# A change to a kernel

A Trainium2 kernel in raw Bass. Each change is traced through the code before it is run; then its result is given, and at the end why.

## The inputs

From the reference program:

~~~python
kernel_name = 'mk_decoder_postln_d2_seqx_r4_80c7e3'
~~~

The reference program's inputs, by name, type and shape:

~~~text
x: float32 [8, 256, 256]
ctx_1024: float32 [8, 120, 256]
L0_attn_kernel: float32 [3, 16, 256, 64]
L0_attn_WO: float32 [1, 1024, 256]
L0_xattn_Wq: float32 [256, 256]
L0_xattn_bq: float32 [256]
L0_xattn_Wk: float32 [256, 256]
L0_xattn_bk: float32 [256]
L0_xattn_Wv: float32 [256, 256]
L0_xattn_bv: float32 [256]
L0_xattn_Wo: float32 [256, 256]
L0_xattn_bo: float32 [256]
L0_ffn_w_gate: float32 [1024, 256]
L0_ffn_w_up: float32 [1024, 256]
L0_ffn_w_down: float32 [256, 1024]
L1_attn_ln1_g: float32 [256]
L1_attn_ln1_b: float32 [256]
L1_attn_ln2_g: float32 [256]
L1_attn_ln2_b: float32 [256]
L1_attn_Wq: float32 [256, 256]
L1_attn_bq: float32 [256]
L1_attn_Wk: float32 [256, 256]
L1_attn_bk: float32 [256]
L1_attn_Wv: float32 [256, 256]
L1_attn_bv: float32 [256]
L1_attn_Wi: float32 [256, 1]
L1_attn_bi: float32 [1]
L1_attn_Wf: float32 [256, 1]
L1_attn_bf: float32 [1]
L1_attn_Wo: float32 [256, 256]
L1_attn_bo: float32 [256]
L1_attn_W1: float32 [256, 768]
L1_attn_b1: float32 [768]
L1_attn_W2: float32 [768, 256]
L1_attn_b2: float32 [256]
L1_xattn_Wq: float32 [256, 256]
L1_xattn_bq: float32 [256]
L1_xattn_Wk1: float32 [256, 256]
L1_xattn_bk1: float32 [256]
L1_xattn_Wk2: float32 [256, 256]
L1_xattn_bk2: float32 [256]
L1_xattn_Wv1: float32 [256, 256]
L1_xattn_bv1: float32 [256]
L1_xattn_Wv2: float32 [256, 256]
L1_xattn_bv2: float32 [256]
L1_xattn_Wo: float32 [256, 256]
L1_xattn_bo: float32 [256]
L1_xattn_g0: float32 [256]
L1_xattn_beta0: float32 [256]
L1_xattn_g1: float32 [256]
L1_xattn_beta1: float32 [256]
L1_ffn_cn_w1: float32 [256, 256]
L1_ffn_cn_b1: float32 [256]
L1_ffn_cn_w2: float32 [256, 128]
L1_ffn_cn_b2: float32 [128]
L1_ffn_cn_w3: float32 [128, 64]
L1_ffn_cn_b3: float32 [64]
L1_ffn_cn_w4: float32 [64, 1]
L1_ffn_cn_b4: float32 [1]
L1_ffn_gc_w1: float32 [256, 128]
L1_ffn_gc_b1: float32 [128]
L1_ffn_gc_w2: float32 [128, 64]
L1_ffn_gc_b2: float32 [64]
L1_ffn_gc_w3: float32 [64, 1]
L1_ffn_gc_b3: float32 [1]
L1_ffn_adaptive_range: float32 [1]
~~~

## The kernel

This version passes the check below. Parts that the changes do not touch are left out, as marked.

~~~python
from contextlib import ExitStack
import concourse.bass as bass
from concourse import mybir
ALU = mybir.AluOpType
ACT = mybir.ActivationFunctionType
AX = mybir.AxisListType
F32 = mybir.dt.float32
BF16 = mybir.dt.bfloat16
P = 128
EPS = 1e-5
MAGIC = 12582912.0
COL_NAMES = ["L0_xattn_bq", "L0_xattn_bk", "L1_attn_ln1_g", "L1_attn_ln1_b", "L1_attn_ln2_g",
# ... lines 13 to 19 left out
    def __init__(self, sem, per, before=0, stride=1):
        self.sem, self.per, self.before, self.stride = sem, per, before, stride
    def at(self, it, k):
        return it * self.per + self.before + self.stride * (k - 1) + 1
def first_pass(it):
    return isinstance(it, int) and it == 0
def decoder(nc, I, out):
    x = I["x"]
    B, S, D = x.shape
# ... lines 29 to 32 left out
    NB = 2
# ... lines 34 to 48 left out
    with ExitStack() as es:
        def sb(name, shape, dt=F32):
            return es.enter_context(nc.sbuf_tensor(name, shape, dt))
        def signal(name, per=1):
            return Signal(es.enter_context(nc.semaphore(name)), per)
        def signals(name, steps, each=1):
            sem = es.enter_context(nc.semaphore(name))
            return {n: Signal(sem, each * len(steps), each * i) for i, n in enumerate(steps)}
        def signal_rounds(name, steps, rounds=1):
            sem = es.enter_context(nc.semaphore(name))
            return [Signal(sem, rounds * len(steps), i, len(steps)) for i in range(len(steps))]
        PS = es.enter_context(nc.psum_tensor("PS", [P, 8, 512], F32))
        def bank(n):
            return PS[:, n, :]
        def bank16(n):
            return PS[:, n, :].bitcast(BF16)
        SCORE_X = (2, 0)
        TOKEN_X = (3, 6)
        ATTEND = (4, 5, 3, 6)
        SCORE_1 = (3, 4, 5, 6)
        MLP_OUT = (2, 1)
        QUERY_1 = (2, 0)
# ... lines 71 to 77 stand in the diff
        ident16 = sb("ident16", [P, P], BF16)
        upto = sb("upto", [P, S])
        ones = upto[:, P:2 * P]
        causal = sb("causal", [P, TS, S])
        head_mask = sb("head_mask", [P, HC])
        head_mask16 = sb("head_mask16", [P, HC])
        quarter_mask, quarter_mask16 = sb("quarter_mask", [P, HC // 2]), sb("quarter_mask16", [P, HC // 2])
        parity_mask16 = sb("parity_mask16", [P, 2])
        pair_ones = sb("pair_ones", [P, 2, 2 * DH])
        minus_half = sb("minus_half", [P, 2 * T])
        table_probe = sb("table_probe", [P, 1])
        dve_pause, pool_pause = sb("dve_pause", [P, TS]), sb("pool_pause", [P, 2])
        def view(room, first, parts, shape, dt=F32):
            n = 1
            for d in shape:
                n *= d
            words = n if dt == F32 else n // 2
            flat = room[0:parts, first:first + words]
            flat = flat if dt == F32 else flat.bitcast(dt)
            names = ["abcde"[i] for i in range(len(shape))]
# ... lines 98 to 105 left out
        wg16 = sb("wg16", [P, KD, F0], BF16)
# ... lines 107 to 143 left out
        xs = {"1": view(x1_room, 0, P, [T, D]), "2": view(x2_room, 0, P, [T, D])}
        xs["m"] = xs["z0"] = xs["z1"] = xs["1"]
        xs["4"] = xs["2"]
        xs["3"], xs["h"], xs["5"] = (view(r, 0, P, [T, D]) for r in (x3_room, xh_room, x5_room))
        y = xs["5"]
        res = sb("res", [P, T, D])
# ... lines 150 to 213 left out
        xb1 = xs["4"]
# ... lines 215 to 227 left out
        z1g = xs["z1"]
# ... lines 229 to 244 left out
        gth = sb("gth", [P, NB])
        base = sb("base", [P, NB])
        wn = {"gate": view(late, 0, P, [KD, F0]), "up": view(late, 2048, P, [KD, F0]), "down": view(late, 4096, P, [C0, D])}
        x_in, xt_in, opening = signal("x_in", 16), Signal(es.enter_context(nc.semaphore("xt_in")), 16 * NB, -16), signal("opening")
        ctx_in_s = signal("ctx_in", 16 * NB)
        got = {n: signal("got_" + n) for n in ("v0", "qk0", "o0", "x0", "ffn0", "ctx", "attn1", "x1", "ffn1",
                                               "cols", "rows")}
        out_sent = signal("out_sent", 16)
        filled = signal("filled")
        const_ready = signal("const_ready")
        zeroed = signal("zeroed")
        small_ready = signal("small_ready")
        w_summed = signal("w_summed")
        w_totalled = signal("w_totalled")
        w_scaled = signal("w_scaled")
        w_rounding = signal("w_rounding")
        w_rounded = signal("w_rounded")
        signs_done = signal("signs_done")
        TURNS = ("x1", "h", "m", "x4", "c0")
        turned, kept = signals("turned", TURNS, NB), signals("turn_kept", TURNS, NB)
# ... lines 265 to 275 stand in the diff
        v0_done, v0_kept = signal("v0_done", 2 * T), signal("v0_kept", 2 * T)
        q0_done, q0_kept = signal("q0_done", J), signal("q0_kept", J)
        k0_done, k0_kept = signal("k0_done", J), signal("k0_kept", J)
        U0 = J * NB
        s0_done, m0_done, p0_done = signal("s0_done", U0 * 2), signal("m0_done", U0 * 2), signal("p0_done", U0 * 2)
        i0_done, n0_done = signal("i0_done", U0), signal("n0_done", U0)
        t0_done = signal("t0_done", U0)
        t0_kept_v, t0_kept_a = signal("t0_kept_dve", U0), signal("t0_kept_act", U0)
        av0_done, o0_kept = signal("av0_done", U0), signal("o0_kept", J)
        y0_done = signal("y0_done", TS)
        kx_done, kx_kept, kxm_done = signal("kx_done"), signal("kx_kept"), signal("kxm_done", NB * KD)
        vx_done, vx_kept = signal("vx_done"), signal("vx_kept")
        k1_done, k1_kept, k1m_done = signal("k1_done", 2), signal("k1_kept", 2), signal("k1m_done", NB * KD)
        v1_done, v1_kept = signal("v1_done", 2), signal("v1_kept", 2)
        UX = NB * KD * TS
        qx_done, qx_kept = signal("qx_done", NB), signal("qx_kept", NB)
        sx_done, mx_done, dx_done, px_done = (signal(n, UX) for n in ("sx_done", "mx_done", "dx_done", "px_done"))
        tx_done, tx_kept = signal("tx_done", UX), signal("tx_kept", UX)
        avx_done, ix_done, ox_kept = (signal(n, NB * KD) for n in ("avx_done", "ix_done", "ox_kept"))
        xb_done, yx_done = signal("xb_done"), signal("yx_done", TS)
# ... lines 296 to 325 left out
        z0g_done = signal("z0g_done", NB)
# ... lines 327 to 334 left out
        hh1_kept = signal("hh1_kept", CB * KD)
# ... lines 336 to 374 left out
        def _(sp):
# ... lines 376 to 429 left out
        def _(pe):
# ... lines 431 to 439 left out
            def turn_sum3(it, b):
                pe.wait_ge(summed["3"].sem, summed["3"].at(it, b + 1))
                turn(it, "h", res, b)
# ... lines 443 to 457 left out
            def idle_products(count):
                for _ in range(count):
                    pe.matmul(bank(7), wg16[:, 0, 0:P], wg16[:, 0, 0:512], start=True, stop=True)
# ... lines 461 to 463 left out
            def values0(it, n):
                t, h = n // 2, n % 2
                if n == 0:
                    pe.wait_ge(xt_in.sem, xt_in.at(it, 16 * NB))
                    pe.wait_ge(vx_kept.sem, vx_kept.at(it - 1, 1))
                    if first_pass(it - 1):
                        pe.wait_ge(folded.sem, len(FOLDED))
                elif n > 1:
                    pe.wait_ge(v0_kept.sem, v0_kept.at(it, n))
                for k in range(KD):
                    mm = pe.matmul(bank(VALUE_FILL[n]), turned_x[:, k, t * P:(t + 1) * P],
                                   wv0[:, k, h * 512:(h + 1) * 512], start=(k == 0), stop=(k == KD - 1))
                mm.then_inc(v0_done.sem, 1)
# ... lines 477 to 485 left out
            def queries0(it, j):
                if j == 0:
                    pe.wait_ge(v0_kept.sem, v0_kept.at(it, 2 * T))
                else:
                    pe.wait_ge(q0_kept.sem, q0_kept.at(it, j))
                for k in range(KD):
                    mm = pe.matmul(bank(7), wq0[:, k, j * P:(j + 1) * P], turned_x[:, k, :],
                                   start=(k == 0), stop=(k == KD - 1))
                mm.then_inc(q0_done.sem, 1)
            def half_queries0(it, j, b):
                if b == 0:
                    pe.wait_ge(q0_kept.sem, q0_kept.at(it, j))
                for k in range(KD):
                    mm = pe.matmul(bank(7)[:, b * S:(b + 1) * S], wq0[:, k, j * P:(j + 1) * P],
                                   turned_x[:, k, b * S:(b + 1) * S], start=(k == 0), stop=(k == KD - 1))
                if b == NB - 1:
                    mm.then_inc(q0_done.sem, 1)
# ... lines 503 to 659 left out
            def scores_x(it, n):
                b, c, st = n // 4, n // 2 % 2, n % 2
                if n < 2:
                    pe.wait_ge(qx_kept.sem, qx_kept.at(it, n + 1))
                pe.wait_ge(kxm_done.sem, kxm_done.at(it, n // 2 + 1))
                if n > 1:
                    pe.wait_ge(dx_done.sem, dx_done.at(it, n - 1))
                for g in range(2):
                    rows = slice(64 * g, 64 * (g + 1))
                    mm = pe.matmul(bank(SCORE_X[n % 2] + g)[:, 0:4 * M], qx[rows, c, b * S + st * P:b * S + (st + 1) * P],
                                   kxm[rows, n // 2 % 2, :, :], start=True, stop=True)
                mm.then_inc(sx_done.sem, 1)
            def turn_x(it, n):
                pe.wait_ge(px_done.sem, px_done.at(it, n + 1))
                if n > 0:
                    pe.wait_ge(tx_kept.sem, tx_kept.at(it, n))
                else:
                    pe.wait_ge(qx_kept.sem, qx_kept.at(it, NB))
                for h in range(HC):
                    for g in range(2):
                        rows = slice(64 * g, 64 * (g + 1))
                        mm = pe.transpose(bank(4 + g)[0:M, h * 64:(h + 1) * 64], ex[rows, n % 2, h, :], ident[rows, rows])
                mm.then_inc(tx_done.sem, 1)
# ... lines 683 to 698 left out
            def out_x(it, b):
                pe.wait_ge(ox_kept.sem, ox_kept.at(it, KD * (b + 1)))
                pe.wait_ge(dx_done.sem, dx_done.at(it, UX - 1))
# ... lines 702 to 709 left out
            def gate(it, t):
# ... lines 711 to 713 left out
                for g in range(2):
                    for k in range(KD):
                        mm = pe.matmul(bank(4 + g), xqt[:, k, t * P:(t + 1) * P], wg16[:, k, g * 512:(g + 1) * 512],
# ... lines 717 to 813 left out
            def queries_1(it, b):
                pe.wait_ge(kept["x4"].sem, kept["x4"].at(it, b + 1))
                project_columns(c_w["Wq"], b, QUERY_1[b], turned_a).then_inc(q1_done.sem, 1)
# ... lines 817 to 840 left out
                                       start=(par == 0 and kv == 0), stop=(par == 1 and kv == 1))
                mm.then_inc(av1_done.sem, 1)
            def turn_back(it, b):
                pe.wait_ge(o1_kept.sem, o1_kept.at(it, KD * (b + 1)))
                for ts in range(TS):
                    for c in range(KD):
                        mm = pe.transpose(bank(BACK[b])[:, ts * D + c * P:ts * D + (c + 1) * P],
                                          o1[:, c, b * S + ts * P:b * S + (ts + 1) * P], ident[:, :])
                mm.then_inc(o1_turned.sem, 1)
            def out_1(it, b):
                pe.wait_ge(o1_kept.sem, o1_kept.at(it, KD * (b + 1)))
                project_batch(it, o1, c_w["Wo"], KD, b, OUT_1[b]).then_inc(y5_done.sem, 1)
            def net_1(it, b):
                pe.wait_ge(kept["c0"].sem, kept["c0"].at(it, b + 1))
                project_columns(n_w1, b, HIDDEN[b], turned_a).then_inc(hh1_done.sem, 1)
            def net_1_twisted(it, b):
                for c in range(KD):
                    for k in range(KD):
                        weight = n_w1[:, 0, c * P:(c + 1) * P] if k == 0 else n_w1m[:, c * P:(c + 1) * P]
                        mm = pe.matmul(bank(TWISTED[b])[:, c * S:(c + 1) * S], weight,
                                       turned_a[:, 1 - k, b * S:(b + 1) * S], start=(k == 0), stop=(k == KD - 1))
                mm.then_inc(hh1x_done.sem, 1)
            def net_2(it, r, b):
                for k in range(KD):
                    pe.wait_ge(hh1_kept.sem, hh1_kept.at(it, KD * (NB * r + b) + k + 1))
                    mm = pe.matmul(bank(3 + b)[:, 0:S], n_w2[:, k, :], h1[:, k, b * S:(b + 1) * S],
                                   start=(k == 0), stop=(k == KD - 1))
                mm.then_inc(hh2_done.sem, 1)
            def net_3(it, r, b):
                pe.wait_ge(hh2_kept.sem, hh2_kept.at(it, NB * r + b + 1))
                pe.matmul(bank(3 + b)[0:G3, S:2 * S], n_w3[:, :], h2[:, b * S:(b + 1) * S], start=True, stop=True
                          ).then_inc(hh3_done.sem, 1)
            def net_4(it, r, b):
                pe.wait_ge(hh3_kept.sem, hh3_kept.at(it, NB * r + b + 1))
                pe.matmul(bank(3 + b)[:, 0:S], n_w4_wide[:, :], h3[:, b * S:(b + 1) * S], start=True, stop=True
                          ).then_inc(tf_done.sem, 1)
            def global_net_1(it, b, then):
                pe.wait_ge(kept["c0"].sem, kept["c0"].at(it, b + 1))
                if then is not None:
                    pe.wait_ge(k0_kept.sem, k0_kept.at(then, 2))
                for k in range(KD):
                    mm = pe.matmul(bank(5)[:, b:b + 1], g_w1[:, k, :], gsum[:, k, b:b + 1], start=(k == 0), stop=(k == KD - 1))
                mm.then_inc(gg1_done.sem, 1)
            def global_net_2(it, b):
                pe.wait_ge(gg1_kept.sem, gg1_kept.at(it, b + 1))
                pe.matmul(bank(5)[0:G3, 2 + b:3 + b], g_w2[:, :], gh1[:, b:b + 1], start=True, stop=True).then_inc(gg2_done.sem, 1)
# ... lines 887 to 889 left out
            def coupled_ffn(it, then=None):
                for step in STEPS:
                    for b, r in step:
                        if r == 0:
                            pe.wait_ge(normed["5"].sem, normed["5"].at(it, b + 1))
                            turn(it, "c0", xs["5"], b)
                            if then is not None:
                                keys0(then, 3, b)
                            else:
                                idle_products(3)
# ... lines 900 to 902 left out
                    if step == STEPS[2]:
                        if then is not None:
                            both_keys0(then, 4)
                        else:
                            idle_products(7)
# ... lines 908 to 911 left out
                    if step == STEPS[-1] and then is None:
                        idle_products(8)
                    for b, r in step:
                        if step == STEPS[2] and r == 2:
                            if then is not None:
                                pe.wait_ge(k0_kept.sem, k0_kept.at(then, 5))
                            idle_products(3)
# ... lines 919 to 967 left out
                    out0(it, t, (J - 2, 0)[t % 2], J)
                    if first_pass(it) and t == 1:
                        fold_bias(3)
                if first_pass(it):
                    fold_mean(3)
            def cross0(it, then=None):
                turn_normed(it, "x1", xs["1"], 0)
                if then is not None:
                    values0(then, 0)
                else:
                    pe.wait_ge(vx_kept.sem, vx_kept.at(it, 1))
                    idle_products(2)
                queries_x(it, 0)
                if then is not None:
                    half_values0(then, 1, 0)
                turn_normed(it, "x1", xs["1"], 1)
                scores_x(it, 0)
                queries_x(it, 1)
                if then is not None:
                    half_values0(then, 1, 1)
# ... lines 988 to 1004 stand in the diff
                    values0(then, 6)
                else:
                    idle_products(6)
                out_x(it, 1)
                if then is not None:
                    half_values0(then, 7, 0)
                else:
                    idle_products(3)
            def ffn0(it, then=None):
                if first_pass(it):
                    pe.wait_ge(w_rounded.sem, 3)
                turn_quantized(it, 0)
                if then is not None:
                    half_values0(then, 7, 1)
                else:
                    idle_products(2)
                gate(it, 0)
                up(it, 0)
                context1(it, 0)
                gate(it, 1)
                if then is not None:
                    queries0(then, 0)
                else:
                    idle_products(4)
                turn_quantized(it, 1)
                up(it, 1)
# ... lines 1031 to 1051 stand in the diff
                if then is not None:
                    queries0(then, 3)
            def attn1(it, then=None):
                turn_sum3(it, 0)
                if then is None:
                    idle_products(2)
                turn_sum3(it, 1)
                gates(it, 0)
                values_m(it, 0)
                gates(it, 1)
                outputs_m(it, 0)
                values_m(it, 1)
                outputs_m(it, 1)
                decays(it)
                if then is not None:
                    queries0(then, 4)
                else:
                    idle_products(4)
                attend_m(it)
                for kv in range(2):
                    context1_values(it, kv)
                turn_normed(it, "m", xs["m"], 0)
                if then is not None:
                    queries0(then, 5)
                else:
                    idle_products(4)
                for u in range(C1):
                    if u == 2:
                        pe.wait_ge(v1_kept.sem, v1_kept.at(it, 2))
                        turn_normed(it, "m", xs["m"], 1)
                    mlp1(it, u)
                for b in range(NB):
                    mlp2(it, b)
            def cross1(it, then=None):
                turn_normed(it, "x4", xs["4"], 0)
                if then is not None:
                    half_queries0(then, 6, 0)
                else:
                    idle_products(3)
                queries_1(it, 0)
                if then is not None:
                    half_queries0(then, 6, 1)
                else:
                    idle_products(4)
# ... lines 1096 to 1116 stand in the diff
                    if n == GX // 2 * HC + 4:
                        turn_back(it, 0)
                    if n == GX // 2 * HC + 8:
                        out_1(it, 0)
                if then is not None:
                    both_keys0(then, 0)
                else:
                    idle_products(7)
                weigh_1(it, 2 * GX - 1)
                turn_back(it, 1)
                out_1(it, 1)
                if then is not None:
                    both_keys0(then, 1)
                    both_keys0(then, 2)
                else:
                    idle_products(18)
            def one_pass(it, last=None, then=None):
                attn0(it, last, then)
                cross0(it, then)
                ffn0(it, then)
# ... lines 1137 to 1153 left out
        def _(act):
# ... lines 1155 to 1173 left out
            def keep_q0(it, j):
                act.wait_ge(q0_done.sem, q0_done.at(it, j + 1))
                act.mul(q0[:, j, :], bank(7), W0).then_inc(q0_kept.sem, 1)
# ... lines 1177 to 1218 left out
            def cross0(it, then=None):
# ... lines 1220 to 1231 left out
                for n in range(UX):
                    if n + 1 < UX:
# ... lines 1234 to 1245 left out
            def ffn0(it, then=None):
# ... lines 1247 to 1260 left out
                                   scale=gate_scale[:, t:t + 1]).then_inc(silu_done.sem, 1)
                def hidden_of(t):
                    act.wait_ge(h_tmp.sem, h_tmp.at(it, t + 1))
                    if t > 1:
                        act.wait_ge(hq_turned.sem, hq_turned.at(it, t - 1))
                    act.activation(hq[:, t % 2, :], hid[:, t % 2, :], ACT.Identity, bias=minus_magic[:, 0:1]
                                   ).then_inc(h_q.sem, 1)
                keep_quantized(0)
                if then is not None:
                    keep_v0(then, 7)
                silu_of(0)
                context_keys(it, 0)
                silu_of(1)
                if then is not None:
                    keep_q0(then, 0)
                keep_quantized(1)
                hidden_of(0)
                silu_of(2)
                keep_hidden(0)
                hidden_of(1)
# ... lines 1281 to 1290 stand in the diff
                    keep_q0(then, 2)
                load_table(ACT.Exp)
                if then is not None:
                    keep_q0(then, 3)
            def context_keys(it, kv):
                act.wait_ge(k1_done.sem, k1_done.at(it, kv + 1))
                for c in range(KD):
                    op = act.activation(k1[:, kv, c, :], bank(TOKEN_X[1])[:, c * NC:(c + 1) * NC], ACT.Identity,
                                        bias=col["L1_xattn_bk%d" % (kv + 1)][:, c:c + 1])
                op.then_inc(k1_kept.sem, 1)
            def attn1(it, then=None):
                keep(it, "h", 0)
                keep(it, "h", 1)
                act.wait_ge(fi_abs.sem, fi_abs.at(it, 1))
                act.activation(zl_fi[:, :, :], za_fi[:, :, :], ACT.Exp, scale=-1.0).then_inc(fi_exp.sem, 1)
                act.wait_ge(fi_exp.sem, fi_exp.at(it, 1))
                act.activation(zl_fi[:, :, :], zl_fi[:, :, :], ACT.Ln, bias=1.0).then_inc(fi_ln.sem, 1)
                for hf in range(TS):
                    act.wait_ge(om_biased.sem, om_biased.at(it, hf + 1))
                    act.activation(om[:, 2 * hf:2 * hf + 2, :], om[:, 2 * hf:2 * hf + 2, :], ACT.Tanh, scale=0.5
# ... lines 1311 to 1318 left out
                if then is not None:
                    keep_q0(then, 4)
                keep(it, "m", 0, col["L1_attn_ln2_g"], col["L1_attn_ln2_b"])
                if then is not None:
                    keep_q0(then, 5)
                def square(u):
                    b, c0 = u // (C1 // 2), 2 * (u % (C1 // 2))
                    act.wait_ge(lm_done.sem, lm_done.at(it, u + 1))
                    act.activation(mt[:, c0:c0 + 2, b * S:(b + 1) * S], lm[:, u % 2, :].rearrange("p (c s) -> p c s", c=2),
                                   ACT.Square).then_inc(mt_done.sem, 1)
                for u in range(C1):
                    c0 = 2 * (u % (C1 // 2))
                    if u == 2:
                        keep(it, "m", 1, col["L1_attn_ln2_g"], col["L1_attn_ln2_b"])
                    act.wait_ge(z1_done.sem, z1_done.at(it, u + 1))
                    if u > 1:
                        act.wait_ge(lm_done.sem, lm_done.at(it, u - 1))
                    for c in range(2):
                        op = act.activation(zm[:, u % 2, c * S:(c + 1) * S], bank(ATTEND[u % 4])[:, c * S:(c + 1) * S],
                                            ACT.Identity, bias=col["L1_attn_b1"][:, c0 + c:c0 + c + 1])
                    op.then_inc(z1_kept.sem, 1)
                    if u >= 1:
                        square(u - 1)
                square(C1 - 1)
            def cross1(it, then=None):
                keep(it, "x4", 0)
                keep_queries(it, 0, QUERY_1[0], q1, col["L1_xattn_bq"], q1_done, q1_kept)
# ... lines 1346 to 1356 stand in the diff
                    if r == 0:
                        if m > 1:
                            act.wait_ge(av1_done.sem, av1_done.at(it, m - 1))
                        if m > 1:
                            act.wait_ge(i1_done.sem, i1_done.at(it, m - 1))
                    for kv in range(2):
                        op = act.activation(e1[:, par, r, kv, :], bank(SCORE_1[r])[0:M, kv * S:(kv + 1) * S], ACT.Exp,
                                            bias=nmax1[:, par, r, kv:kv + 1], accum_out=sum1[:, par, r, kv:kv + 1])
                    op.then_inc(p1_done.sem, 1)
                if then is not None:
                    keep_k0(then, 0)
                load_table(ACT.Gelu)
                if then is not None:
                    keep_k0(then, 1)
                    keep_k0(then, 2)
            def coupled_ffn(it, then=None):
                def keep_c0(b):
                    n = TURN_BANK["c0"][b]
                    act.wait_ge(turned["c0"].sem, turned["c0"].at(it, b + 1))
                    for c in range(KD):
# ... lines 1377 to 1458 left out
        def _(dve):
# ... lines 1460 to 1475 left out
            def apply_norm(it, name, src, dst, b):
                dve.wait_ge(rstd_ready[name].sem, rstd_ready[name].at(it, b + 1))
                for t in range(TS * b, TS * b + TS):
                    op = dve.tensor_scalar(dst[:, t, :], src(t), mv[:, t, 0:1], rstd[:, t:t + 1], ALU.subtract, ALU.mult)
                op.then_inc(normed[name].sem, 1)
            def norm_summed(it, name, b):
                dve.wait_ge(summed[name].sem, summed[name].at(it, b + 1))
                norm_stats(it, name, of(res), b)
            def of(tile):
                return lambda t: tile[:, t, :]
# ... lines 1486 to 1503 left out
            def round_weight(i, n, step):
# ... lines 1505 to 1511 left out
                else:
                    dve.wait_ge(w_rounding.sem, 2 * i + 2)
                    dst = {"gate": wg16, "up": wu16, "down": wd16}[n][:, :, :].rearrange("p a b -> p (a b)")
# ... lines 1515 to 1542 left out
            def attn0(it, last=None, then=None):
                for u in range(U0 + 2):
# ... lines 1545 to 1556 left out
                    if last is not None and u == 7:
                        apply_norm(last, "out", of(res), y, 0)
                    if last is not None and u == 9:
                        norm_summed(last, "out", 1)
                    if last is not None and u == 11:
                        apply_norm(last, "out", of(res), y, 1)
# ... lines 1563 to 1577 left out
            def cross0(it):
                dve.wait_ge(x_in.sem, x_in.at(it, 16))
                def sum_1(b):
                    dve.wait_ge(y0_done.sem, y0_done.at(it, b + 1))
                    dve.tensor_tensor(pair(res, b), halfbank(0, b), pair(xa, b), ALU.add).then_inc(summed["1"].sem, 1)
                sum_1(0)
                norm_summed(it, "1", 0)
                apply_norm(it, "1", of(res), xs["1"], 0)
# ... lines 1586 to 1588 left out
                norm_summed(it, "1", 1)
                apply_norm(it, "1", of(res), xs["1"], 1)
                def sum_2(b):
                    dve.wait_ge(yx_done.sem, yx_done.at(it, b + 1))
                    dve.wait_ge(xb_done.sem, xb_done.at(it, 1))
                    dve.tensor_tensor(pair(res, b), tokens_of(TOKEN_X[b]), pair(xb, b), ALU.add).then_inc(summed["2"].sem, 1)
                    norm_summed(it, "2", b)
                def quantize(hf):
                    h = slice(2 * hf, 2 * hf + 2)
                    dve.wait_ge(normed["2"].sem, normed["2"].at(it, hf + 1))
                    dve.tensor_reduce(amax[:, h], xs["2"][:, h, :], AX.X, ALU.max, apply_absolute_value=True).then_inc(a_max.sem, 1)
# ... lines 1600 to 1608 left out
                    for t in (2 * hf, 2 * hf + 1):
                        op = dve.tensor_scalar(qtmp[:, t, :], xs["2"][:, t, :], qscale[:, t:t + 1], MAGIC, ALU.mult, ALU.add)
# ... lines 1611 to 1633 left out
                for n in range(UX):
# ... lines 1635 to 1640 left out
                apply_norm(it, "2", of(res), xs["2"], 0)
                quantize(0)
                sum_2(1)
                apply_norm(it, "2", of(res), xs["2"], 1)
# ... lines 1645 to 1674 left out
                for b in range(NB):
                    dve.wait_ge(y3_done.sem, y3_done.at(it, b + 1))
                    for t in range(TS * b, TS * b + TS):
                        op = dve.scalar_tensor_tensor(out=res[:, t, :], in0=bank(TOKEN_X[b])[:, (t % 2) * D:(t % 2 + 1) * D],
                                                      scalar=down_scale[:, t:t + 1], in1=xs["2"][:, t, :],
                                                      op0=ALU.mult, op1=ALU.add)
                    op.then_inc(summed["3"].sem, 1)
                    norm_summed(it, "3", b)
                if not first_pass(it):
                    dve.wait_ge(out_sent.sem, out_sent.per * it)
            def attn1(it):
# ... lines 1686 to 1730 left out
                for t in range(T):
# ... lines 1732 to 1740 left out
                    dve.scalar_tensor_tensor(out=res[:, t, :], in0=gated[:, t, :], scalar=dinv[:, t:t + 1], in1=xs["3"][:, t, :],
                                             op0=ALU.mult, op1=ALU.add).then_inc(xm_done.sem, 1)
                    if t % TS == TS - 1:
                        dve.wait_ge(xm_done.sem, xm_done.at(it, t + 1))
                        norm_stats(it, "m", of(res), t // TS)
                        apply_norm(it, "m", of(res), xs["m"], t // TS)
                for kv in range(2):
                    keep_context_values(it, kv)
                for u in range(C1):
# ... lines 1750 to 1754 left out
                    if u == 0:
                        dve.tensor_tensor(xr[:, :, :], res[:, :, :], xs["3"][:, :, :], ALU.add).then_inc(xr_part.sem, 1)
# ... lines 1757 to 1760 left out
                for b in range(NB):
                    dve.wait_ge(y4_done.sem, y4_done.at(it, b + 1))
                    dve.wait_ge(xr_done.sem, xr_done.at(it, 1))
                    dve.tensor_tensor(pair(res, b), tokens_of(MLP_OUT[b]), pair(xr, b), ALU.add).then_inc(summed["4"].sem, 1)
                    norm_summed(it, "4", b)
                    apply_norm(it, "4", of(res), xs["4"], b)
            def cross1(it):
# ... lines 1768 to 1787 left out
                def stats_z0(b):
                    dve.wait_ge(o1_turned.sem, o1_turned.at(it, b + 1))
                    norm_stats(it, "z0", z0_of, b)
                def centre_z0(b):
# ... lines 1792 to 1794 left out
                    op.then_inc(z0g_done.sem, 1)
                def scale_z0(b):
                    dve.wait_ge(z0g_done.sem, z0g_done.at(it, b + 1))
                    dve.wait_ge(rstd_ready["z0"].sem, rstd_ready["z0"].at(it, b + 1))
# ... lines 1799 to 1801 left out
                    op.then_inc(normed["z0"].sem, 1)
                def sum_z1(b):
                    dve.wait_ge(y5_done.sem, y5_done.at(it, b + 1))
                    dve.wait_ge(rstd_ready["z0"].sem, rstd_ready["z0"].at(it, b + 1))
                    for ts in range(TS):
                        op = dve.scalar_tensor_tensor(out=res[:, TS * b + ts, :], in0=tokens_of(OUT_1[b])[:, ts, :],
# ... lines 1808 to 1811 left out
                    dve.wait_ge(normed["z0"].sem, normed["z0"].at(it, b + 1))
                    dve.scalar_tensor_tensor(out=pair(res, b), in0=pair(res, b), scalar=0.0, in1=pair(aff, b),
                                             op0=ALU.max, op1=ALU.add).then_inc(summed["z1"].sem, 1)
                def centre_z1(b):
                    for t in range(TS * b, TS * b + TS):
                        op = dve.scalar_tensor_tensor(out=z1g[:, t, :], in0=res[:, t, :], scalar=mv[:, t, 0:1],
                                                      in1=row["L1_xattn_g1"], op0=ALU.subtract, op1=ALU.mult)
                    op.then_inc(z1g_done.sem, 1)
                def sum_5(b):
                    dve.wait_ge(x4b_done.sem, x4b_done.at(it, 1))
                    dve.wait_ge(z1g_done.sem, z1g_done.at(it, b + 1))
                    dve.wait_ge(rstd_ready["z1"].sem, rstd_ready["z1"].at(it, b + 1))
                    for t in range(TS * b, TS * b + TS):
                        op = dve.scalar_tensor_tensor(out=res[:, t, :], in0=z1g[:, t, :], scalar=rstd[:, t:t + 1],
                                                      in1=xb1[:, t, :], op0=ALU.mult, op1=ALU.add)
                    op.then_inc(summed["5"].sem, 1)
                for n in range(GX * HC):
                    m, par, r = n // HP, n // HP % 2, n % HP
                    dve.wait_ge(s1_done.sem, s1_done.at(it, n + 1))
                    if r == 0:
                        if m > 1:
                            dve.wait_ge(p1_done.sem, p1_done.at(it, HP * (m - 1)))
                    dve.tensor_reduce(nmax1[:, par, r, :], bank(SCORE_1[r])[0:M, :].rearrange("p (v s) -> p v s", v=2), AX.X,
                                      ALU.max, negate=True).then_inc(m1_done.sem, 1)
                    if r == 1 and m:
                        scale_values(m - 1)
                    if r == 3 and par == 0 and m > 1:
                        keep_o1(m // 2 - 1)
                    if n == GX // 2 * HC + 6:
                        stats_z0(0)
                    if n == GX // 2 * HC + 7:
                        centre_z0(0)
                    if n == GX // 2 * HC + 10:
                        scale_z0(0)
                sum_z1(0)
                scale_values(2 * GX - 1)
# ... lines 1848 to 1859 stand in the diff
                sum_5(1)
                norm_summed(it, "5", 1)
                apply_norm(it, "5", of(res), xs["5"], 1)
            def couple(it, r, b):
                n = NB * r + b + 1
                if r == 0:
                    dve.wait_ge(gg3_tanh.sem, gg3_tanh.at(it, b + 1))
                    dve.tensor_scalar(base[:, b:b + 1], gth[:, b:b + 1], reach7[:, 0:1], 0.1, ALU.mult, ALU.add
                                      ).then_inc(base_done.sem, 1)
                    dve.wait_ge(base_done.sem, base_done.at(it, b + 1))
                dve.wait_ge(tf_tanh.sem, tf_tanh.at(it, n))
                if r == CYCLES - 1:
                    dve.tensor_scalar(mixed[64:128, b, :], tf[64:128, b, :], reach3[64:128, 0:1], base[64:128, b:b + 1],
                                      ALU.mult, ALU.add).then_inc(cpl_done.sem, 1)
                    return
                dve.tensor_scalar(cpl[r][:, b, :], tf[:, b, :], reach3[:, 0:1], base[:, b:b + 1], ALU.mult, ALU.add
                                  ).then_inc(cpl_done.sem, 1)
                dve.wait_ge(cpl_done.sem, cpl_done.at(it, n))
                by = cpl[r][:, b, :]
                for c in range(KD):
# ... lines 1880 to 1898 left out
            def coupled_ffn(it, then):
# ... lines 1900 to 1908 left out
                norm_summed(it, "out", 0)
# ... lines 1910 to 1918 left out
            def scale_out(it, b):
# ... lines 1920 to 1928 left out
                for t in range(TS * b, TS * b + TS):
                    op = dve.tensor_scalar(res[:, t, :], xs["5"][:, t, :], out_coef[:, t, 0:1], None, ALU.mult)
                op.then_inc(x5_scaled.sem, 1)
            def add_out(it, b):
                dve.wait_ge(x5_scaled.sem, x5_scaled.at(it, b + 1))
                dve.wait_ge(x5_twist_done.sem, x5_twist_done.at(it, b + 1))
                for t in range(TS * b, TS * b + TS):
                    op = dve.scalar_tensor_tensor(out=res[:, t, :], in0=x5_twisted[:, t, :], scalar=out_coef[:, t, 1:2],
                                                  in1=res[:, t, :], op0=ALU.mult, op1=ALU.add)
# ... lines 1938 to 1966 left out
            apply_norm(NI - 1, "out", of(res), y, 0)
            keep_coef(NI - 1, 1)
            sum_out(NI - 1, 1)
            norm_summed(NI - 1, "out", 1)
            apply_norm(NI - 1, "out", of(res), y, 1)
        @blk.gpsimd
        def _(pool):
            def pause(k):
                pool.tensor_tensor(pool_pause[:, k % 2:k % 2 + 1], minus_half[:, 0:1], minus_half[:, 0:1], ALU.add)
            def rstd_of(it, name, b):
                h = slice(TS * b, TS * b + TS)
                pool.wait_ge(var_ready[name].sem, var_ready[name].at(it, b + 1))
                pool.tensor_tensor(rstd[:, h], var[:, h], minus_half[:, h], ALU.pow).then_inc(rstd_ready[name].sem, 1)
            def rstds_of(it, name):
                for b in range(NB):
                    rstd_of(it, name, b)
# ... lines 1983 to 1994 left out
            def quantize_second(it):
# ... lines 1996 to 1998 left out
                for t in range(TS, T):
                    op = pool.tensor_scalar(qtmp[:, t, :], xs["2"][:, t, :], qscale[:, t:t + 1], MAGIC, ALU.mult, ALU.add)
# ... lines 2001 to 2008 left out
            def layer0(it, last=None):
                if last is not None:
                    rstd_of(last, "out", 0)
                for u in range(U0):
# ... lines 2013 to 2021 left out
                    if last is not None and u == 9:
                        rstd_of(last, "out", 1)
# ... lines 2024 to 2041 left out
                pool.tensor_tensor(xb[:, :, :], xs["1"][:, :, :], row["L0_xattn_bo"][:, :].unsqueeze(1).to_broadcast([P, T, D]),
# ... lines 2043 to 2049 left out
                for b in range(NB):
# ... lines 2051 to 2055 left out
                    for t in range(TS * b, TS * b + TS):
                        op = pool.tensor_scalar(xs["3"][:, t, :], res[:, t, :], mv[:, t, 0:1], rstd_h[:, b, 1, t % TS:t % TS + 1],
                                                ALU.subtract, ALU.mult)
                    op.then_inc(normed["3"].sem, 1)
            def layer1(it):
                def mask_1(g):
                    b, c = g // KD, g % KD
                    if g > 1:
                        pool.wait_ge(s1_done.sem, s1_done.at(it, HC * (g - 1)))
                    pause(g)
                    for kv in range(2):
                        for par in range(2):
                            op = pool.tensor_scalar(k1m[g % 2][:, kv, par, :], k1[:, kv, c, b * M:(b + 1) * M],
                                                    parity_mask16[:, par:par + 1], 1.0, ALU.mult, ALU.mult)
                    op.then_inc(k1m_done.sem, 1)
                rstds_of(it, "m")
                pool.wait_ge(k1_kept.sem, k1_kept.at(it, 2))
                pool.wait_ge(turned["m"].sem, turned["m"].at(it, NB))
                mask_1(0)
                mask_1(1)
                rstds_of(it, "4")
                pool.wait_ge(turned["x4"].sem, turned["x4"].at(it, NB))
                pool.tensor_tensor(xb1[:, :, :], xs["4"][:, :, :], row["L1_xattn_beta1"][:, :].unsqueeze(1).to_broadcast([P, T, D]),
                                   ALU.add).then_inc(x4b_done.sem, 1)
                mask_1(2)
# ... lines 2081 to 2088 stand in the diff
                    h = slice(TS * b, TS * b + TS)
                    pool.wait_ge(normed["5"].sem, normed["5"].at(it, b + 1))
                    for to, of, sign in ((0, 128, 1.0), (64, 192, -1.0), (128, 0, -1.0), (192, 64, 1.0)):
                        op = pool.tensor_scalar(x5_twisted[:, h, to:to + 64], xs["5"][:, h, of:of + 64], sign, 1.0, ALU.mult, ALU.mult)
                    op.then_inc(x5_twist_done.sem, 1)
                pool.wait_ge(x5_twist_done.sem, x5_twist_done.at(it, NB))
                for b in range(NB):
                    pool.wait_ge(cpl_done.sem, cpl_done.at(it, NB + b + 1))
                    pool.tensor_tensor(mixed[0:32, b, :], cpl[0][0:32, b, :], cpl[1][0:32, b, :], ALU.mult).then_inc(mix_product.sem, 1)
                    pool.wait_ge(mix_product.sem, mix_product.at(it, b + 1))
                    pool.tensor_scalar(mixed[0:32, b, :], mixed[0:32, b, :], -1.0, 1.0, ALU.mult, ALU.add).then_inc(mix_plain.sem, 1)
                    pool.wait_ge(mix_plain.sem, mix_plain.at(it, b + 1))
                    pool.tensor_tensor(mixed[32:64, b, :], cpl[0][32:64, b, :], cpl[1][32:64, b, :], ALU.add).then_inc(mix_ready.sem, 1)
                    pool.wait_ge(mix_ready.sem, mix_ready.at(it, b + 1))
            pool.memset(ident[:, :], 0.0).then_inc(filled.sem, 1)
            pool.memset(ident16[:, :], 0.0).then_inc(filled.sem, 1)
            pool.memset(upto[:, :], 1.0).then_inc(filled.sem, 1)
            pool.memset(causal[:, :, :], 0.0).then_inc(filled.sem, 1)
            pool.memset(head_mask[:, :], 1.0).then_inc(filled.sem, 1)
            pool.memset(head_mask16[:, :], 1.0 / 16).then_inc(filled.sem, 1)
# ... lines 2109 to 2177 left out
~~~

## The check

Each version is built for the chip and then run in the instruction-level simulator with its race detector on. The run must end, and the outputs must be finite and agree with the reference within bounds. A version can fail by a data race, a semaphore race, a deadlock, NaN or inf, wrong values, a read of memory that it has not written, or a refusal by the build. The simulator fills memory that was never written with NaN and refuses most reads of bytes that still belong to an earlier tile.

## Change 1, to the kernel above

~~~diff
--- before.py
+++ after.py
@@ -71,7 +71,7 @@
         BACK, OUT_1 = (0, 3), (1, 4)
         HIDDEN, TWISTED = (2, 6), (1, 0)
         TURN_BANK = {"x1": (0, 1), "h": (0, 1), "m": (0, 1), "x4": (0, 1), "c0": (1, 0)}
-        IDLE_1 = {8: 4, 12: 2, 16: 2, 28: 2}
+        IDLE_1 = {12: 2, 16: 2, 28: 2}
         VALUE_FILL = (7, 6, 7, 7, 7, 7, 7, 7)
         KEY_FILL = (7, 5, 7, 7, 7, 5, 7, 7)
         ident = sb("ident", [P, P])
@@ -265,11 +265,11 @@
         def signals_at(name, steps, each, places):
             sem = es.enter_context(nc.semaphore(name))
             return {n: Signal(sem, each, *places[n]) for n in steps}
-        TAIL = {"z0": (10, 2), "z1": (11, 3), "5": (13, 2)}
+        TAIL = {"z0": (10, 3), "z1": (11, 3), "5": (12, 3)}
         EARLY = {"1": (0, 1), "2": (2, 1), "3": (4, 1), "m": (6, 1), "4": (8, 1)}
         NORMS = {**EARLY, **TAIL, "out": (16, 1)}
         stats, aggr, var_ready, rstd_ready = (signals_at(n, NORMS, 18, NORMS) for n in ("stats", "aggr", "var_ready", "rstd_ready"))
-        APPLIED = {**EARLY, "z0": (10, 1), "5": (12, 1), "out": (14, 1)}
+        APPLIED = {**EARLY, "z0": (10, 2), "5": (11, 2), "out": (14, 1)}
         normed = signals_at("normed", APPLIED, 16, APPLIED)
         SUMS = {"1": (0, 1), "2": (2, 1), "3": (4, 1), "4": (6, 1), "z1": (8, 2), "5": (9, 2), "out": (12, 1)}
         summed = signals_at("summed", SUMS, 14, SUMS)
@@ -988,17 +988,19 @@
                 else:
                     idle_products(2)
                 scores_x(it, 1)
-                for n in range(UX):
+                for n in range(0, UX, 2):
                     if n + 2 < UX:
                         scores_x(it, n + 2)
                     turn_x(it, n)
-                    if n % 2 == 0:
-                        if then is not None:
-                            values0(then, 2 + n // 2)
-                        else:
-                            idle_products(5)
-                    if n % 2 == 0 and n > 0:
+                    if n + 3 < UX:
+                        scores_x(it, n + 3)
+                    if then is not None:
+                        values0(then, 2 + n // 2)
+                    else:
+                        idle_products(5)
+                    if n > 0:
                         weigh_x(it, n // 2 - 1, then)
+                    turn_x(it, n + 1)
                 out_x(it, 0)
                 weigh_x(it, NB * KD - 1)
                 if then is not None:
@@ -1031,21 +1033,29 @@
                 gate(it, 2)
                 up(it, 2)
                 turn_hidden(it, 0)
+                if then is not None:
+                    half_queries0(then, 1, 0)
+                else:
+                    idle_products(3)
                 down(it, 0)
                 gate(it, 3)
                 turn_hidden(it, 1)
                 up(it, 3)
+                if then is not None:
+                    half_queries0(then, 1, 1)
+                else:
+                    idle_products(2)
                 down(it, 1)
                 context1(it, 1)
                 turn_hidden(it, 2)
                 if then is not None:
-                    queries0(then, 1)
+                    half_queries0(then, 2, 0)
                 else:
                     idle_products(3)
                 down(it, 2)
                 turn_hidden(it, 3)
                 if then is not None:
-                    queries0(then, 2)
+                    half_queries0(then, 2, 1)
                 else:
                     idle_products(3)
                 down(it, 3)
@@ -1096,21 +1106,19 @@
                 for n in range(0, GX * HC, 2):
                     scores_1(it, n)
                     if n in IDLE_1:
-                        if then is not None and n == 8:
+                        if then is not None and n == 12:
                             pe.wait_ge(q0_kept.sem, q0_kept.at(then, J))
                         idle_products(IDLE_1[n])
                     if n == 2:
+                        if then is not None:
+                            queries0(then, 7)
+                        else:
+                            idle_products(7)
+                        for _ in range(3):
+                            pe.matmul(bank(QUERY_1[1]), wg16[:, 0, 0:P], wg16[:, 0, 0:512], start=True, stop=True)
+                    if n == 4:
                         turn_normed(it, "x4", xs["4"], 1)
-                        if then is not None:
-                            half_queries0(then, 7, 0)
-                        else:
-                            idle_products(4)
-                    if n == 4:
-                        if then is not None:
-                            half_queries0(then, 7, 1)
-                        else:
-                            idle_products(3)
-                    if n == 6:
+                    if n == 8:
                         queries_1(it, 1)
                     if n % HP == 2 and n > HP:
                         weigh_1(it, n // HP - 1)
@@ -1281,10 +1289,10 @@
                 silu_of(3)
                 keep_hidden(1)
                 hidden_of(2)
+                if then is not None:
+                    keep_q0(then, 1)
                 context_keys(it, 1)
                 keep_hidden(2)
-                if then is not None:
-                    keep_q0(then, 1)
                 hidden_of(3)
                 keep_hidden(3)
                 if then is not None:
@@ -1346,11 +1354,11 @@
                 if then is not None:
                     keep_q0(then, 6)
                 for n in range(GX * HC):
-                    if n == 4:
+                    if n == 4 and then is not None:
+                        keep_q0(then, 7)
+                    if n == 6:
                         keep(it, "x4", 1)
-                    if n == 6 and then is not None:
-                        keep_q0(then, 7)
-                    if n == 8:
+                    if n == 10:
                         keep_queries(it, 1, QUERY_1[1], q1, col["L1_xattn_bq"], q1_done, q1_kept)
                     m, par, r = n // HP, n // HP % 2, n % HP
                     act.wait_ge(m1_done.sem, m1_done.at(it, n + 1))
@@ -1848,12 +1856,12 @@
                 norm_summed(it, "z1", 0)
                 keep_o1(GX - 1)
                 centre_z1(0)
+                sum_5(0)
+                norm_summed(it, "5", 0)
                 stats_z0(1)
+                apply_norm(it, "5", of(res), xs["5"], 0)
                 centre_z0(1)
                 scale_z0(1)
-                sum_5(0)
-                norm_summed(it, "5", 0)
-                apply_norm(it, "5", of(res), xs["5"], 0)
                 sum_z1(1)
                 norm_summed(it, "z1", 1)
                 centre_z1(1)
@@ -2081,8 +2089,8 @@
                 mask_1(3)
                 rstd_of(it, "z0", 0)
                 rstd_of(it, "z1", 0)
+                rstd_of(it, "5", 0)
                 rstd_of(it, "z0", 1)
-                rstd_of(it, "5", 0)
                 rstd_of(it, "z1", 1)
                 rstd_of(it, "5", 1)
                 for b in range(NB):
~~~

### Trace

1. Hunks in order.
- `IDLE_1` loses key 8: four idle matmuls into bank 7 go.
- `TAIL`, `APPLIED`: new places for "z0" and "5" on `stats`, `aggr`, `var_ready`, `rstd_ready`, `normed`.
- PE `cross0`: loop in pairs; `scores_x(n+3)` moves ahead of `values0` and `weigh_x`; banks 0 to 7.
- PE `ffn0`: `queries0(then,1)` and `(then,2)` become halves in bank 7; new idle products.
- PE `cross1`: `q0_kept` wait moves to n == 12; `queries0(then,7)` at n == 2; three new matmuls into `bank(QUERY_1[1])`; `turn_normed("x4",1)` at 4; `queries_1(it,1)` at 8.
- ACT `ffn0`: `keep_q0(then,1)` moves before `context_keys(it,1)`.
- ACT `cross1`: `keep_q0(7)` at 4, `keep("x4",1)` at 6, `keep_queries(1)` at 10.
- DVE `cross1`: `sum_5(0)`, `norm_summed("5",0)` before `stats_z0(1)`; `apply_norm("5",0)` before `centre_z0(1)`.
- Pool: `rstd_of("5",0)` before `rstd_of("z0",1)`.

2. Do the new places match the new orders? `at(it,k) = it*per + before + stride*(k-1) + 1`. New `TAIL`: z0 gives 11, 14; z1 gives 12, 15; "5" gives 13, 16; "out" 17, 18. DVE order of `norm_stats`: z0(0), z1(0), 5(0), z0(1), z1(1), 5(1), that is 11 to 16. Pool order: z0,0; z1,0; 5,0; z0,1; z1,1; 5,1, the same. `APPLIED`: z0 gives 11, 13; "5" gives 12, 14. DVE order: `scale_z0(0)`, `apply_norm("5",0)`, `scale_z0(1)`, `apply_norm("5",1)`: 11, 12, 13, 14. All counts agree.

3. Do the moved DVE steps share bytes? `mv`, `rstd`, `res` are indexed by `t` in `range(TS*b, TS*b+TS)` and `var` by `h`, so 5(0) uses t = 0, 1 and z0(1) uses t = 2, 3. `apply_norm("5",0)` waits for `rstd_ready` 13, which Pool gives after `var_ready` 13, earlier on DVE. `sum_5(0)` waits on `x4b_done`, `z1g_done` 1 and `rstd_ready` 12, none of which needs `stats_z0(1)`. No cycle. The body of `norm_stats` is left out.

4. PE `cross0`, UX = 2*2*2 = 8. New order: s2, t0, s3, v2, t1; s4, t2, s5, v3, w0, t3; s6, t4, s7, v4, w1, t5; t6, v5, w2, t7. `sx_done` still rises in order 0 to 7 and `tx_done` likewise. `scores_x(3)` writes banks 0, 1 after `dx_done.at(it, 2)`, the reader of score 1, which needs no `turn_x(1)`. `weigh_x` keeps its place after `turn_x(n)` and before `turn_x(n+1)`. `scores_x(5)` needs `dx_done` 4 and `kxm_done` 3; `scores_x(4)` already waited on the latter. The printed waits close this; the ACT and DVE loop bodies are left out.

5. PE `ffn0`, bank 7. `half_queries0(then,1,0)` waits `q0_kept.at(then,1)`; ACT runs `keep_q0(then,0)` before `keep_quantized(1)` and `keep_hidden(0)`, so it comes in time. The first half writes columns 0:S with `start=(k == 0)`; the second half's start clears the bank's written-bits but not data, per the Trainium skill, PSUM — Partial Sum Buffer, and the first group is finished by then. A matmul onto columns 0:S of bank 7 between the halves would matter: `gate` uses banks 4, 5; the banks of `down`, `up`, `turn_hidden` are left out. `q0_done` 2 rises before `context1(it,1)`, and ACT waits for it before `context_keys(it,1)`: same order on both engines. `half_queries0(then,2,0)` waits `q0_kept` 2, which needs only `hidden_of(2)` ahead of it. `queries0(then,3)` waits `q0_kept` 3, after `keep_hidden(3)`, as before. No deadlock.

6. PE `cross1`, bank 7. `queries0(then,7)` waits `q0_kept.at(then,7)`, so `keep_q0(then,6)` has read the bank. ACT reads it again at n == 4. The next writes to bank 7 are the idle products at n == 12, behind `q0_kept.at(then, J)`. That closes bank 7.

7. The three new matmuls. `QUERY_1 = (2, 0)`, so they write all 512 columns of bank 0, at n == 2, with no wait of their own and on every pass. Who last read bank 0? `TURN_BANK["x4"] = (0, 1)`: `keep(it,"x4",0)` on ACT reads bank 0, and `queries_1(it,0)` waits `kept["x4"].at(it,1)` earlier on PE. Closed. Before that, `ATTEND` uses 3 to 6, `MLP_OUT = (2, 1)` uses banks 2 and 1, and "m" b = 0 in bank 0 was overwritten by the "x4" turn already. Between `queries_1(it,0)` and n == 2 bank 0 has no printed reader: `SCORE_1` is 3 to 6, `keep_queries(0)` reads bank 2. The one open candidate is `weigh_1`, left out; it first runs at `n % HP == 2 and n > HP`, after these matmuls. The operands `wg16[:, 0, 0:P]` and `wg16[:, 0, 0:512]` are bf16 in SBUF, the output is one fp32 bank, and `w_rounded` 3 was awaited in the first `ffn0`. `queries_1(it,1)` later overwrites bank 0 through `project_columns`; matmuls complete in program order, per the Trainium skill, TensorE: Matmul & The Clock Gate.

8. Does the later `queries_1(it,1)` still come in time? PE at n == 4 turns "x4" b = 1 into bank 1; ACT keeps it at its n == 6, needing the exps up to 5, which need scores issued by PE at n == 4. PE waits `kept["x4"]` 2 at n == 8. ACT reads bank 0 at n == 10, after exps up to 9; `scores_1(it,8)` precedes the query. Batch 1 starts at n = GX//2*HC; `IDLE_1` key 28 and the offsets +4, +8, +10 fit GX*HC = 32, so 16. The wait of `scores_1` on `q1_kept` is left out, and ACT's n == 10 does not depend on score 16.

9. Bank 0 after that: `turn_back(it,0)` at n = 20 writes `BACK[0]` = 0. `scores_1(16)` into bank 3 and `weigh_1` at n = 18 depend on ACT exps of n ≥ 12, which follow the `keep_queries` at 10 on ACT; `o1_kept.at(it, 2)` comes from DVE `keep_o1(0)` at n = 19, after `p1_done.at(it, HP*(m-1))` at m = 4, the exp of n = 11 with HP = 4. That exp's activation completes after the bank 0 read in ACT's FIFO queue. Bank 1: `out_1(it,0)` at n = 24 follows `kept["x4"]` 2. The turn at n == 4 into bank 1 needs `normed["4"]` 2, after DVE read `MLP_OUT[1]` = 1.

10. Weighing. The semaphore places agree with both orders, no printed wait forms a cycle, and no new bytes are read unwritten. The riskiest new access is the unguarded write of bank 0 by the three matmuls, closed by `pe.wait_ge(kept["x4"].sem, kept["x4"].at(it, b + 1))` in `queries_1(it,0)`. A race in left-out bodies (`weigh_1`, the ACT loop of `cross0`) remains possible, but the printed lines show none. The forecast is a pass.

Verdict before the run: it passes the check (chance of passing: 70 in 100).

### Result

The version failed with a data race.

~~~text
PsumBankConflict: PSUM bank conflict (core 0): PE WRITE(PS) and the earlier DVE READ(PS) both use PSUM bank 3, partitions 0-31, and nothing orders them: the earlier instruction is DVE instruction #400 and engine PE is only synchronized with DVE instructions through #398.
Prior Instruction I-9460 : DVE TensorScalarPtr out=[dt.float32@x5_room_set+768:[[1024, 128], [1, 256]]] in=[dt.float32@PS_set+1792:[[4096, 128], [1, 256]], dt.float32@mv_set+6:[[8, 128], [1, 1]], dt.float32@rows_set+2048:[[3072, 128], [1, 256]]] op0=AluOpType.subtract reverse0=False op1=AluOpType.mult reverse1=False apply_transpose=False is_tensor_scalar_addr=False is_scalar_tensor_tensor=True is_tensor_tensor_scan=False negate_second_output=False  update:S[z0g_done]++1
Current Instruction I-1681 :  PE Matmult wait:S[hh1_kept]>=1 out=[dt.float32@PS_set+1536:[[4096, 128], [1, 256]]] in=[dt.float32@work_set+13312:[[18624, 128], [1, 256]], dt.float32@late_set+7680:[[8192, 128], [1, 128]]] start_tensor_calc=True stop_tensor_calc=False tile_size=(128, 128) tile_position=(0, 0) 
~~~

## Trying a fix

PE's instruction is `net_2` for r = 0, b = 0: it waits `hh1_kept` 1 and writes offset 1536, bank 3, columns 0:256. DVE #400 reads offset 1792 of that bank with `mv_set+6`, so t = 3: the last op of `centre_z0(1)`, where `BACK[1]` is 3. PE reaches `net_2` behind `normed["5"]` for batch 0. The change put `apply_norm(it, "5", of(res), xs["5"], 0)` before `centre_z0(1)`; its two ops are likely #397 and #398, so the signal no longer covers #399 and #400. A repair that keeps both in bank 3 must order both reads before `net_2`. Moving only `centre_z0(1)` ahead of that `apply_norm` does so without another semaphore wait and keeps `sum_5(0)` early. Bank 4 needs nothing: `sum_z1(1)` still precedes batch 1's `apply_norm`.

~~~diff
--- before.py
+++ after.py
@@ -1860,6 +1860,6 @@
                 norm_summed(it, "5", 0)
                 stats_z0(1)
+                centre_z0(1)
                 apply_norm(it, "5", of(res), xs["5"], 0)
-                centre_z0(1)
                 scale_z0(1)
                 sum_z1(1)
~~~

`normed["5"]` for batch 0 now rises after both bank 3 reads, so `net_2` is ordered behind them. `normed` still counts 11, 12, 13, 14, because `apply_norm` stays ahead of `scale_z0(1)`; the `TAIL` order is untouched. `centre_z0(1)` again follows `stats_z0(1)` directly, and it writes t = 2, 3 while `apply_norm` writes t = 0, 1. The remaining risk is a later fault that this first stop hid, likely in left-out bodies or the final pass. A pass is expected. Chance of passing: 84 in 100.

The patched version passed the check.

The run confirms the order: both bank 3 reads of `centre_z0(1)` now precede the increment that PE awaits. The patch cures the fault and adds no wait. It gives up one piece of the change, batch 0's `apply_norm` ahead of `centre_z0(1)`. A PE wait for both batches' `z0g_done` before `net_2` for batch 0 in each pass would order the same reads and keep that piece. The patched version was not run on a chip.

## Why change 1 failed

The Trainium skill, PSUM — Partial Sum Buffer, gives the rule: two engines that use one bank and quadrant at the same time collide even at disjoint columns, so a semaphore has to keep them apart. Before the change, PE's wait on `normed["5"]` in `coupled_ffn` did so, because `centre_z0(1)` ran earlier on DVE. On a chip an overlap would raise the collision error and can give the reader wrong data (not run); whether the timing overlaps is not shown.

The trace in hindsight. Step 3 went wrong. It asked "Do the moved DVE steps share bytes?" and tested only `mv`, `rstd`, `res`, `var`, the waits of the moved steps and cycles. Step 2's counts hold, but matching counts do not show that a wait still covers the same work. No step listed what the increment of `normed["5"]` for batch 0 used to cover: `centre_z0(1)` and `scale_z0(1)` came after it in the changed order.

The body of `centre_z0` is left out, but the printed code pointed to the bank: `BACK, OUT_1 = (0, 3), (1, 4)`, `turn_back` writing `bank(BACK[b])`, `stats_z0` waiting on `o1_turned`, and `net_2` writing `bank(3 + b)` with `hh1_kept` as its own wait. The calls of `net_2` in `coupled_ffn` are left out too; that batch 0's `normed["5"]` is PE's last link to DVE there is read from the printed wait and from the message's "through #398". Step 9 followed `BACK[0]`, but no step followed bank 3 from `turn_back(it, 1)` into `coupled_ffn`. Step 10 therefore named the bank 0 matmuls as the riskiest access, and its forecast of a pass was wrong.

Step 9 also misnamed a call: at n = 19, m = 4, so `keep_o1(m // 2 - 1)` is `keep_o1(1)`; `keep_o1(0)` runs at n = 11. This slip did not bear on the failure.

To carry over. When an instruction that increments a semaphore moves earlier on its engine, list the instructions that it now precedes. For the SBUF bytes and the PSUM banks and quadrants that they use, find the later conflicting accesses by other engines and the wait that still orders each.
